# A change to a kernel

A Trainium2 kernel in raw Bass. Each change is traced through the code before it is run; then its result is given, and at the end why.

## The inputs

From the reference program:

~~~python
kernel_name = 'mk_decoder_postln_d1_seqx_r8_bbb4d6'
~~~

The reference program's inputs, by name, type and shape:

~~~text
x: float32 [16, 128, 128]
ctx_1024: float32 [16, 128, 128]
L0_attn_ln_gamma: float32 [128]
L0_attn_ln_beta: float32 [128]
L0_attn_w_qkv: float32 [128, 3072]
L0_attn_w_out: float32 [1024, 128]
L0_attn_b_out: float32 [128]
L0_ffn_gate_w: float32 [128, 8]
L0_ffn_gate_b: float32 [8]
L0_ffn_w1: float32 [8, 128, 512]
L0_ffn_b1: float32 [8, 512]
L0_ffn_w2: float32 [8, 512, 128]
L0_ffn_b2: float32 [8, 128]
L0_ffn_ln_g: float32 [128]
L0_ffn_ln_b: float32 [128]
~~~

## The kernel

This version passes the check below. Parts that the changes do not touch are left out, as marked.

~~~python
# ... lines 1 to 3 stand in the diff
F32 = mybir.dt.float32
F32R = mybir.dt.float32r
U32 = mybir.dt.uint32
ALU = mybir.AluOpType
ACT = mybir.ActivationFunctionType
AX = mybir.AxisListType
B, N, D = 16, 128, 128
H, HD = 16, 64
PAIRS = H // 2
QUADS = H // 4
E, F = 8, 512
FT = F // 128
CHUNK = 512
BLOCK = 512
NBLOCKS = B * N // BLOCK
TPB = BLOCK // N
WCOLS = E * F // B
EPS = 1e-5
INV_TEMP = 1.0 / 0.9
# ... lines 23 to 28 left out
def made(count, most):
    return min(count, most) if isinstance(count, int) else count
class Count:
    def __init__(self, register, times=1, plus=0):
        self.register, self.times, self.plus = register, times, plus
    def __add__(self, n):
        return Count(self.register, self.times, self.plus + n)
    def __sub__(self, n):
        return self + -n
    def __mul__(self, n):
        return Count(self.register, self.times * n, self.plus * n)
    __radd__, __rmul__ = __add__, __mul__
def at(n):
    if isinstance(n, int):
        return n
    value = n.register * n.times if n.times != 1 else n.register
    return value + n.plus if n.plus else value
class Turn:
    def __init__(self, i, parity):
        self.i, self.parity, self.b = i, parity, 2 * i + parity
    def has(self, k):
        return not isinstance(self.b, int) or 0 <= self.b + k < B
    def ring(self, k):
        return (self.parity + k) % 2
def turns(eng, iteration):
    for b in range(-3, 4):
        iteration(Turn(b // 2, b % 2))
    with eng.Fori(0, B // 2 - 4) as i:
        iteration(Turn(Count(i, 1, 2), 0))
# ... lines 58 to 63 stand in the diff
def decoder_kernel(nc, x, ctx_kv, ln_gamma, ln_beta, w_qkv, w_out, b_out, gate_w, gate_b,
                   w1, b1, w2, b2, ffn_g, ffn_b, rope, masks, out):
    with ExitStack() as stack:
        def sb(name, shape, dt=F32):
            return stack.enter_context(nc.sbuf_tensor(name, shape, dt))
        def sem(name):
            return stack.enter_context(nc.semaphore(name))
        gates_dram = nc.dram_tensor("gates_by_expert", (E, B * N), F32, kind="Internal").ap()
        ps = stack.enter_context(nc.psum_tensor("ps", [128, 8, 512], F32))
        proj_ps = [ps[:, 0, :], ps[:, 1, :]]
        turn_ps = ps[:, 2, :]
        score_ps = [ps[:, 3, :], ps[:, 4, :]]
# ... lines 76 to 85 stand in the diff
        ropes = sb("ropes", [128, 2, 2, HD])
        vec_rows = sb("vec_rows", [2 + E * FT, 128])
        vec_cols = sb("vec_cols", [128, 2 + E * FT])
        gamma, beta = vec_cols[:, 0:1], vec_cols[:, 1:2]
        bout_bc = sb("bout_bc", [128, D])
        gateb_bc = sb("gateb_bc", [128, E])
        ffng_bc = sb("ffng_bc", [128, D])
        ffnb_bc = sb("ffnb_bc", [128, D])
# ... lines 94 to 99 stand in the diff
        wout = sb("wout", [128, PAIRS, D])
        w_stage = sb("w_stage", [128, 2, 2, WCOLS])
        w_hi = sb("w_hi", [128, 2, E * F], F32R)
        w_lo = sb("w_lo", [128, 2, E * F], F32R)
        x_all = sb("x_all", [128, B, D])
# ... lines 105 to 130 left out
        x2T = sb("x2T", [128, B * N])
        x2T_hi = sb("x2T_hi", [128, B * N], F32R)
        x2T_lo = sb("x2T_lo", [128, B * N], F32R)
        wqkv_in = [x2T[:, c * CHUNK:(c + 1) * CHUNK] for c in range(4)] + [
            v_sb[:, 1, j * CHUNK:(j + 1) * CHUNK] for j in range(2)]
        g_f = [rope_cos[:, n, :] for n in range(2)]
        g_hi = wqkv_hi[:, 0:4, :]
        g_lo = wqkv_lo[:, 0:4, :]
# ... lines 139 to 141 left out
        logits = sb("logits", [128, B, E])
        top = sb("top", [128, B, 8])
        top_at = sb("top_at", [128, B, 8], U32)
        top_atf = sb("top_atf", [128, B, 2])
        pair_g = sb("pair_g", [128, 4, B])
        hot = sb("hot", [128, 2, B, E])
        gates = sb("gates", [128, B, E])
        gatesT = headsT[0:E, :, :, :].rearrange("p r a b -> p (r a b)")
# ... lines 150 to 152 left out
        class Norm:
# ... lines 154 to 162 left out
            def moments(self, dve, tiles, n):
# ... lines 164 to 171 left out
                dve.tensor_scalar(self.veps[:, 0:k], self.mv[:, :, 1], EPS, None,
                                  ALU.add).then_inc(self.s_veps, 1)
            def root(self, pool, n):
                pool.wait_ge(self.s_veps, at(n))
                k = self.rstd.shape[1]
                pool.tensor_tensor(self.rstd[:, :], self.veps[:, :], half[:, :].to_broadcast([128, k]),
                                   ALU.pow).then_inc(self.s_rstd, 1)
# ... lines 179 to 219 left out
        s_exp = sem("exp_made")
# ... lines 221 to 224 left out
        s_x2T_sb = sem("x2T_copied")
# ... lines 226 to 231 left out
        s_x2_lo = sem("x2_lo_made")
        s_w_lo = sem("w_lo_made")
        s_logits = sem("logits_made")
        s_gsteps = sem("gating_steps_done")
        s_gexp = sem("gate_exp_made")
        s_gatesT = sem("gates_transposed")
        s_gatesT_sb = sem("gatesT_copied")
        s_gates_out = sem("gates_stored")
        s_gbc = [sem(f"gates_bc_loaded_{e}") for e in range(E)]
        s_h = sem("hidden_made")
        s_gelu = sem("gelu_made")
        s_g_lo = sem("gelu_lo_made")
        s_oe = sem("expert_out_made")
        s_b2 = sem("b2_part_made")
        s_weighted = sem("expert_weighted")
        s_acc = sem("experts_summed")
# ... lines 248 to 253 left out
        def bcast(v):
            return v.rearrange("(a n) -> a n", a=1).to_broadcast([128, v.shape[0]])
        def store(sp, k):
            sp.wait_ge(s_res, at(k + 1))
            sp.dma_start(out[bass.ds(at(TPB * k), TPB)].rearrange("b p d -> p b d"), res).then_inc(s_out, 16)
        @block.sync
        def _(sp):
            sp.sem_inc(s_out, 16)
            x_t = x.rearrange("b p d -> p b d")
            sp.dma_start(x_all[:, 0:2, :], x_t[:, 0:2, :]).then_inc(s_x[0], 16)
            for c, col in enumerate(CHUNKS):
                sp.dma_start(wqkv_in[c], w_qkv[:, col:col + CHUNK]).then_inc(s_wqkv[c], 16)
            sp.dma_start(x_all[:, 2:B, :], x_t[:, 2:B, :]).then_inc(s_x[1], 16)
            others = [(bout_bc[:, :], bcast(b_out)), (wout[:, :, :], w_out.rearrange("(t p) d -> p t d", p=128)),
                      (cmask[:, :], masks[1]), (iota8[:, :], masks[2][:, 0:E]), (gateb_bc[:, :], bcast(gate_b)),
                      (ffng_bc[:, :], bcast(ffn_g)), (ffnb_bc[:, :], bcast(ffn_b)), (gatew[:, :], gate_w),
                      (b2_rows[:, :], b2)]
            assert 16 * len(others) == CONSTS
            for dst, src in others:
                sp.dma_start(dst, src).then_inc(s_const, 16)
            def iteration(t):
                if t.has(0):
                    r, b = t.ring(0), t.b
                    after(sp, s_w_lo, b - 1)
                    sp.dma_start(w_stage[:, r, 0, :],
                                 w1[at(t.i), :, r * WCOLS:(r + 1) * WCOLS]).then_inc(s_w[r], 16)
                    sp.dma_start(w_stage[:, r, 1, :].rearrange("p (f d) -> p f d", d=D),
                                 w2[at(t.i), r * 2 * 128:(r + 1) * 2 * 128, :].rearrange("(f p) d -> p f d", p=128)
                                 ).then_inc(s_w[r], 16)
                if t.has(-1):
                    r = t.ring(-1)
# ... lines 285 to 292 stand in the diff
                    after(sp, s_weighted, E * (k - 1) + e + 1)
                    sp.dma_start(gates_bc[:, e, :],
# ... lines 295 to 300 stand in the diff
            store(sp, NBLOCKS - 1)
            sp.wait_ge(s_out, 16 * (NBLOCKS + 1))
        @block.scalar
        def _(act):
            for dst, src in [(ident[:, :], masks[0]), (vec_rows[0:1, :], ln_gamma.rearrange("(a n) -> a n", a=1)),
                             (vec_rows[1:2, :], ln_beta.rearrange("(a n) -> a n", a=1)),
                             (vec_rows[2:2 + E * FT, :], b1.rearrange("e (f p) -> (e f) p", p=128))]:
# ... lines 308 to 310 left out
                act.wait_ge(s_wqkv[c], 16)
                act.activation(wqkv_hi[:, c, :], wqkv_in[c], ACT.Copy).then_inc(s_wqkv_hi, 1)
# ... lines 313 to 318 stand in the diff
                for h in range(4):
                    e = act.activation(probs[:, t, h, :], score_ps[t % 2][:, h * N:(h + 1) * N], ACT.Exp,
                                       bias=negmax[:, t, h:h + 1], accum_out=den[:, t, h:h + 1])
                e.then_inc(s_exp, 1)
            def probsT_copy(b, t):
                act.wait_ge(s_probsT, at(4 * b + t + 1))
                after(act, s_pv, 2 * b + t // 2)
# ... lines 326 to 331 left out
            def iteration(t):
# ... lines 333 to 343 left out
                if t.has(2):
                    after(act, s_proj, 6 * (b + 1))
# ... lines 346 to 351 stand in the diff
                if t.has(-1):
                    probsT_copy(b - 1, 3)
# ... lines 354 to 359 stand in the diff
                    rotT_copy(b + 1, t.ring(1), 0)
                if t.has(0):
                    exps(b, 2)
                if t.has(-2):
                    act.wait_ge(s_cneg, at(b - 1))
                    act.activation(cprobs[:, :], cdots[:, :], ACT.Exp, bias=cneg[:, 1:2], scale=CROSS_SCALE,
                                   accum_out=cden[:, 0:1]).then_inc(s_cexp, 1)
                if t.has(-3):
                    act.wait_ge(s_x2T, at(b - 2))
# ... lines 369 to 374 stand in the diff
                    rotT_copy(b + 1, t.ring(1), 1)
                if t.has(0):
# ... lines 377 to 380 left out
                if t.has(1):
                    after(act, s_pv, 2 * b)
# ... lines 383 to 385 left out
                                       ACT.Copy).then_inc(s_v, 1)
                if t.has(0):
# ... lines 388 to 408 stand in the diff
            def wqkv_low(c):
# ... lines 410 to 415 stand in the diff
                o = rot[:, c % 2, :].rearrange("p (h s j) -> p h s j", s=2, j=HD // 2)
                co = rope_cos[:, c % 2, :].rearrange("p (h s j) -> p h s j", s=2, j=HD // 2)
                si = rope_sin[:, c % 2, :].rearrange("p (h s j) -> p h s j", s=2, j=HD // 2)
                pool.tensor_tensor(o[:, :, 0, :], co[:, :, 0, :], si[:, :, 1, :], ALU.add)
                pool.tensor_tensor(o[:, :, 1, :], co[:, :, 1, :], si[:, :, 0, :], ALU.add).then_inc(s_rot, 1)
            def normalise(b, t):
                pool.wait_ge(s_rden, at(4 * b + t + 1))
                pool.tensor_tensor(probs[:, t, :, :], probs[:, t, :, :],
                                   rden[:, t, :].unsqueeze(2).to_broadcast([128, 4, N]),
                                   ALU.mult).then_inc(s_probs, 1)
            def iteration(t):
# ... lines 427 to 437 left out
                if t.has(2):
                    pool.wait_ge(s_xn, at(2 * (b + 3)))
                    pool.tensor_tensor(xn_lo[:, t.ring(2), :], xn_f[:, t.ring(2), :], xn_hi[:, t.ring(2), :],
                                       ALU.subtract).then_inc(s_xn_lo, 1)
                if t.has(-3):
                    pool.wait_ge(s_x2, at(b - 2))
                    pool.tensor_copy(x_all[:, bass.ds(at(b - 3), 1), :], x2[:, t.ring(-3), :].unsqueeze(1)).then_inc(s_x2_kept, 1)
# ... lines 445 to 448 left out
                if isinstance(b, int) and b == -3:
                    wqkv_low(1)
                if isinstance(b, int) and b == -2:
# ... lines 452 to 459 left out
                if t.has(-3):
                    pool.wait_ge(s_x2T_sb, at(2 * (b - 2)))
                    pool.tensor_tensor(x2T_lo[:, bass.ds(at((b - 3) * N), N)], x2T[:, bass.ds(at((b - 3) * N), N)],
                                       x2T_hi[:, bass.ds(at((b - 3) * N), N)], ALU.subtract).then_inc(s_x2_lo, 1)
                if t.has(1):
                    rotate(b + 1, 3)
                if t.has(3):
                    if isinstance(b, int) and b == -3:
                        pool.wait_ge(s_const, CONSTS)
                    pool.wait_ge(s_xc, at(b + 4))
                    pool.tensor_tensor(x_all[:, bass.ds(at(b + 3), 1), :], x_all[:, bass.ds(at(b + 3), 1), :],
                                       bout_bc[:, :].unsqueeze(1), ALU.add).then_inc(s_biased, 1)
                if t.has(0):
# ... lines 473 to 479 stand in the diff
                pool.tensor_tensor(acc, acc, weighted[e % 2], ALU.add).then_inc(s_acc, 1)
            def finish(k):
                norm_f.root(pool, k + 1)
                pool.wait_ge(s_z, at(4 * k + 4))
                pool.tensor_tensor(z2, z1, ffng_bc[:, :].unsqueeze(1).to_broadcast([128, TPB, D]),
                                   ALU.mult).then_inc(s_affine, 1)
                pool.wait_ge(s_affine, at(3 * k + 1))
                pool.tensor_tensor(z2, z2, ffnb_bc[:, :].unsqueeze(1).to_broadcast([128, TPB, D]),
                                   ALU.add).then_inc(s_affine, 1)
                pool.wait_ge(s_affine, at(3 * k + 2))
                pool.tensor_tensor(z2, z2, x_all[:, bass.ds(at(TPB * k), TPB), :], ALU.add).then_inc(s_affine, 1)
                norm_3.root(pool, k + 1)
            def block_of(k, first):
                for e in range(1, E):
                    if e == 2 and not first:
                        finish(k - 1)
                    sum_expert(k, e)
            block_of(0, True)
            with pool.Fori(0, NBLOCKS - 1) as k:
                block_of(Count(k, 1, 1), False)
# ... lines 500 to 505 stand in the diff
                after(dve, s_rot, 4 * b + c - 1)
                p = proj_ps[c % 2].rearrange("p (h j) -> p h j", j=HD)
                for kind, dst in ((COS, rope_cos), (SIN, rope_sin)):
                    table = ropes[:, c % 2, kind, :].unsqueeze(1).to_broadcast([128, CHUNK // HD, HD])
                    ins = dve.tensor_tensor(dst[:, c % 2, :].rearrange("p (h j) -> p h j", j=HD), p, table, ALU.mult)
                ins.then_inc(s_roped, 1)
# ... lines 512 to 515 left out
            def recip(b, t):
                dve.wait_ge(s_exp, at(4 * b + t + 1))
                dve.reciprocal(rden[:, t, :], den[:, t, :]).then_inc(s_rden, 1)
            def heads_copy(b, r, o):
                dve.wait_ge(s_pv, at(2 * b + o + 1))
                dve.tensor_copy(headsT[:, r, 4 * o:4 * o + 4, :].rearrange("p a b -> p (a b)"),
                                pv_ps).then_inc(s_heads, 1)
# ... lines 523 to 528 stand in the diff
                                  ALU.subtract).then_inc(s_wqkv_lo[0], 1)
            def iteration(t):
# ... lines 531 to 535 left out
                if t.has(-3):
                    dve.wait_ge(s_cross, at(b - 2))
                    dve.wait_ge(s_crden, at(b - 2))
                    dve.scalar_tensor_tensor(y2[:, :], small_ps, cden[:, 1:2], x1[:, t.ring(-3), :], ALU.mult,
                                             ALU.add).then_inc(s_y2, 1)
                    dve.wait_ge(s_y2, at(b - 2))
                    norm_2.moments(dve, [y2[:, :]], b - 2)
                if t.has(1):
# ... lines 544 to 549 stand in the diff
                    normed(norm_2, b - 2, x2[:, t.ring(-3), :], y2[:, :]).then_inc(s_x2, 1)
                if t.has(1):
# ... lines 552 to 554 left out
                if t.has(-2):
                    dve.wait_ge(s_dots, at(b - 1))
                    dve.tensor_tensor(cdots[:, :], small_ps, cmask[:, :], ALU.add).then_inc(s_cdots, 1)
                    dve.wait_ge(s_cdots, at(b - 1))
# ... lines 559 to 564 stand in the diff
                    heads_copy(b - 1, t.ring(-1), 1)
                if t.has(1):
                    rope_products(b + 1, 2)
                if t.has(3):
                    if isinstance(b, int):
                        dve.wait_ge(s_x[0 if b + 3 < 2 else 1], 16)
                    norm_x.moments(dve, [x_all[:, bass.ds(at(b + 3), 1), :].rearrange("p a d -> p (a d)")], b + 4)
# ... lines 572 to 575 left out
                if t.has(-1):
                    dve.wait_ge(s_attn, at(b))
                    dve.wait_ge(s_biased, at(b))
                    dve.tensor_tensor(y1[:, :], small_ps, x_all[:, bass.ds(at(b - 1), 1), :].rearrange("p a d -> p (a d)"),
# ... lines 580 to 585 stand in the diff
                    after(dve, s_turned, b + 2)
                    normed(norm_x, b + 4, xc[:, t.ring(3), :],
                           x_all[:, bass.ds(at(b + 3), 1), :].rearrange("p a d -> p (a d)")).then_inc(s_xc, 1)
                if t.has(-1):
                    normed(norm_1, b, x1[:, t.ring(-1), :], y1[:, :]).then_inc(s_x1, 1)
                if t.has(-2):
                    dve.wait_ge(s_cexp, at(b - 1))
# ... lines 593 to 598 stand in the diff
                    wqkv_low(0)
                if isinstance(b, int) and b == -2:
                    wqkv_low(2)
                    wqkv_low(4)
# ... lines 603 to 644 stand in the diff
                after(dve, s_acc, E * k + e - 1)
                dve.tensor_tensor(weighted[e % 2], oe_ps[e % 2], gates_bc[:, e, :], ALU.mult).then_inc(s_weighted, 1)
                if e == 0:
                    dve.wait_ge(s_weighted, at(E * k + 1))
                    dve.wait_ge(s_b2, at(k + 1))
                    after(dve, s_fin, k)
                    dve.tensor_tensor(acc, weighted[0], b2_ps, ALU.add).then_inc(s_acc, 1)
            def finish_stats(k):
                dve.wait_ge(s_fin, at(k + 1))
                norm_f.moments(dve, [fin_ps[:, n * N:(n + 1) * N] for n in range(TPB)], k + 1)
            def finish_norm(k):
                dve.wait_ge(norm_f.s_rstd, at(k + 1))
                for n in range(TPB):
                    dve.tensor_scalar(z1[:, n, :], fin_ps[:, n * N:(n + 1) * N], norm_f.mv[:, n, 0:1],
                                      norm_f.rstd[:, n:n + 1], ALU.subtract, ALU.mult).then_inc(s_z, 1)
            def finish_stats2(k):
                dve.wait_ge(s_affine, at(3 * k + 3))
                norm_3.moments(dve, [z2[:, n, :] for n in range(TPB)], k + 1)
            def finish_norm2(k):
                dve.wait_ge(norm_3.s_rstd, at(k + 1))
                dve.wait_ge(s_out, at(16 * (k + 1)))
                for n in range(TPB):
# ... lines 667 to 696 stand in the diff
            finish_norm(k)
            finish_stats2(k)
            finish_norm2(k)
        @block.tensor
        def _(pe):
            pe.wait_ge(s_first, 16 * 4)
            pe.transpose(probsT_ps[:, 0:2 + E * FT], vec_rows[:, :], ident[0:2 + E * FT, 0:2 + E * FT]).then_inc(s_vecT, 1)
            def project(b, r, c):
                if c == 0:
                    pe.wait_ge(s_xn_lo, at(b + 1))
                if c < 2:
                    after(pe, s_v, 2 * b + c - 1)
                else:
                    pe.wait_ge(s_roped, at(4 * b + c - 1))
                if isinstance(b, int) and b == 0:
# ... lines 712 to 716 left out
            def turned_copied(b):
                after(pe, s_x1ctxT_sb, made(b - 1, B))
                after(pe, s_xn, made(2 * (b + 3), 2 * B))
            def transpose_rot(b, c):
                pe.wait_ge(s_rot, at(4 * b + c + 1))
                after(pe, s_rotT_sb, 4 * b + c)
                if c == 0 and isinstance(b, int):
                    turned_copied(b - 1)
                if c == 1:
                    after(pe, s_x2T_sb, 2 * (b - 3))
                if c == 2:
                    after(pe, s_cprobsT_sb, b - 2)
                if c == 3:
                    turned_copied(b)
                for p in range(4):
                    ins = pe.transpose(turn_ps[:, p * N:(p + 1) * N], rot[:, c % 2, p * 128:(p + 1) * 128], ident[:, :])
                ins.then_inc(s_rotT, 1)
            def turn_three(t):
                b = t.b
                after(pe, s_rotT_sb, made(4 * b + 3, 4 * B))
                if isinstance(b, int):
                    after(pe, s_cprobsT_sb, made(b - 2, B))
                    turned_copied(b - 1)
                if t.has(-2):
                    pe.wait_ge(s_x1, at(b - 1))
                    pe.wait_ge(s_ctx[t.ring(-2)], at(16 * t.i))
                    pe.transpose(turn_ps[:, 0:N], x1[:, t.ring(-2), :], ident[:, :])
                    ins = pe.transpose(turn_ps[:, N:2 * N], ctx_in[:, t.ring(-2), :], ident[:, :])
                if t.has(2):
                    pe.wait_ge(s_xc, at(b + 3))
                    ins = pe.transpose(turn_ps[:, 2 * N:3 * N], xc[:, t.ring(2), :], ident[:, :])
                ins.then_inc(s_turned, 1)
            def scores(b, r, t):
                pe.wait_ge(s_rotT_sb, at(4 * b + (2 if t < 2 else 4)))
                after(pe, s_exp, 4 * b + t - 1)
                for j in range(4):
                    pair, side = head_of(t, j)
                    rows = slice(HD * side, HD * side + HD)
                    ins = pe.matmul(score_ps[t % 2][:, j * N:(j + 1) * N], rotT[rows, r, 0, pair, :],
                                    rotT[rows, r, 1, pair, :], start=True, stop=True)
                ins.then_inc(s_scores, 1)
            def transpose_probs(b, t):
                pe.wait_ge(s_probs, at(4 * b + t + 1))
                after(pe, s_probsT_sb, 4 * b + t)
                for j in range(4):
                    ins = pe.transpose(probsT_ps[:, j * N:(j + 1) * N], probs[:, t, j, :], ident[:, :])
                ins.then_inc(s_probsT, 1)
            def values(b, r, o):
                pe.wait_ge(s_probsT_sb, at(4 * b + 2 * o + 2))
                pe.wait_ge(s_v, at(2 * b + 2))
                after(pe, s_heads, 2 * b + o)
                for j in range(8):
# ... lines 769 to 771 left out
                    ins = pe.matmul(pv_ps[HD * side:HD * side + HD, (j // 2) * N:(j // 2 + 1) * N],
# ... lines 773 to 784 stand in the diff
                if t.has(-3):
                    pe.wait_ge(s_cprobsT_sb, at(b - 2))
                    after(pe, s_y1, made(b - 1, B))
# ... lines 788 to 790 left out
                if t.has(1):
# ... lines 792 to 797 stand in the diff
                    transpose_probs(b - 1, 3)
                if t.has(0):
                    transpose_rot(b, 3)
                if t.has(-2):
                    pe.wait_ge(s_x1ctxT_sb, at(b - 1))
                    after(pe, s_y2, b - 2)
# ... lines 804 to 809 stand in the diff
                    values(b - 1, t.ring(-1), 1)
# ... lines 811 to 815 left out
                if t.has(-1):
                    pe.wait_ge(s_heads, at(2 * b))
                    after(pe, s_cdots, b - 1)
                    if isinstance(b, int) and b == 1:
                        pe.wait_ge(s_const, CONSTS)
                    for p in range(PAIRS):
                        ins = pe.matmul(small_ps, headsT[:, t.ring(-1), p, :], wout[:, p, :], start=(p == 0),
                                        stop=(p == PAIRS - 1))
                    ins.then_inc(s_attn, 1)
                if t.has(-3):
                    pe.wait_ge(s_x2, at(b - 2))
                    after(pe, s_rotT_sb, made(4 * (b + 1) + 1, 4 * B))
# ... lines 828 to 833 stand in the diff
                if t.has(1):
# ... lines 835 to 837 left out
                if t.has(-2):
                    pe.wait_ge(s_cexp, at(b - 1))
# ... lines 840 to 907 stand in the diff
def shape_constants():
    import numpy as np
# ... lines 910 to 919 left out
def kernel(**inputs):
    import numpy as _np
    import concourse.bacc as _bacc
    from concourse import mybir as _mybir
    from concourse.bass_utils import run_bass_kernel_spmd as _run
# ... lines 925 to 930 left out
    args.append(nc.dram_tensor("out_0_dram", (B, N, D), F32, kind="ExternalOutput").ap())
# ... lines 932 to 934 left out
~~~

## The check

Each version is built for the chip and then run in the instruction-level simulator with its race detector on. The run must end, and the outputs must be finite and agree with the reference within bounds. A version can fail by a data race, a semaphore race, a deadlock, NaN or inf, wrong values, a read of memory that it has not written, or a refusal by the build. The simulator fills memory that was never written with NaN and refuses most reads of bytes that still belong to an earlier tile.

## Change 1, to the kernel above

~~~diff
--- before.py
+++ after.py
@@ -1,3 +1,4 @@
+import math
 from contextlib import ExitStack
 import concourse.bass as bass
 from concourse import mybir
@@ -58,6 +59,8 @@
         iteration(Turn(Count(i, 1, 2), 1))
     for b in range(B - 4, B + 3):
         iteration(Turn(b // 2, b % 2))
+def drained(b, slot):
+    return (b, slot) if isinstance(b, int) and b >= B else None
 def after(eng, sem, count):
     if not isinstance(count, int) or count > 0:
         eng.wait_ge(sem, at(count))
@@ -76,10 +79,12 @@
         probsT_ps = ps[:, 5, :]
         pv_ps = ps[:, 6, :]
         small_ps = ps[:, 7, 0:N]
-        h_ps = [ps[:, n, :] for n in range(4)]
+        h_ps = [ps[:, n, :] for n in (0, 1, 3, 6)]
         oe_ps = [ps[:, 4, :], ps[:, 5, :]]
-        b2_ps = ps[:, 6, :]
+        b2_ps = ps[:, 2, :]
         fin_ps = ps[:, 7, :]
+        logits_ps = [oe_ps[0], fin_ps]
+        gatesT_ps = [oe_ps[0], oe_ps[1], h_ps[3], fin_ps]
         ident = sb("ident", [128, 128])
         cmask = sb("cmask", [128, 128])
         iota8 = sb("iota8", [128, E])
@@ -94,6 +99,7 @@
         gatew = sb("gatew", [128, E])
         b2_rows = sb("b2_rows", [E, D])
         half = sb("half", [128, 1])
+        euler = sb("euler", [128, 1])
         hold = sb("hold", [128, 1])
         wqkv_hi = sb("wqkv_hi", [128, 6, CHUNK], F32R)
         wqkv_lo = sb("wqkv_lo", [128, 6, CHUNK], F32R)
@@ -285,8 +291,8 @@
                     after(sp, s_cross, t.b - 2)
                     sp.dma_start(ctx_in[:, r, :], ctx_kv[at(t.b - 1)]).then_inc(s_ctx[r], 16)
             turns(sp, iteration)
-            sp.wait_ge(s_gatesT_sb, TPB)
-            sp.dma_start(gates_dram, gatesT[:, :]).then_inc(s_gates_out, 16)
+            sp.wait_ge(s_gatesT_sb, 1)
+            sp.dma_start(gates_dram[:, 0:BLOCK], gatesT[:, 0:BLOCK]).then_inc(s_gates_out, 16)
             sp.wait_ge(s_gates_out, 16)
             def gates_of(k):
                 for e in range(E):
@@ -295,6 +301,9 @@
                                  gates_dram[e:e + 1, bass.ds(at(BLOCK * k), BLOCK)].to_broadcast([128, BLOCK])
                                  ).then_inc(s_gbc[e], 16)
             gates_of(0)
+            sp.wait_ge(s_gatesT_sb, NBLOCKS)
+            sp.dma_start(gates_dram[:, BLOCK:B * N], gatesT[:, BLOCK:B * N]).then_inc(s_gates_out, 16)
+            sp.wait_ge(s_gates_out, 32)
             with sp.Fori(0, NBLOCKS - 1) as k:
                 gates_of(Count(k, 1, 1))
                 store(sp, Count(k))
@@ -313,6 +322,17 @@
             wqkv_high(0)
             wqkv_high(1)
             act.wait_ge(s_vec, 1)
+            def gelu(k, s):
+                act.wait_ge(s_h, at(E * FT * k + s + 1))
+                after(act, s_g_lo, E * FT * k + s - 1)
+                after(act, s_oe, E * FT * k + s - 3)
+                b1_col = vec_cols[:, 2 + s:3 + s]
+                act.activation(g_f[s % 2], h_ps[s % 4], ACT.Gelu, bias=b1_col).then_inc(s_gelu, 1)
+                act.activation(g_hi[:, s % 4, :], h_ps[s % 4], ACT.Gelu, bias=b1_col).then_inc(s_gelu, 1)
+            early = {(B + 1, 2): 0, (B + 1, 3): 1, (B + 2, 0): 2, (B + 2, 1): 3, (B + 2, 3): 4}
+            def drain(b, slot):
+                if drained(b, slot) in early:
+                    gelu(0, early[b, slot])
             def exps(b, t):
                 act.wait_ge(s_negmax, at(4 * b + t + 1))
                 after(act, s_probsT, 4 * (b - 1) + t + 1)
@@ -346,6 +366,7 @@
                     for xn in (xn_f, xn_hi):
                         act.activation(xn[:, t.ring(2), :], turn_ps[:, 2 * N:3 * N], ACT.Identity, bias=beta,
                                        scale=gamma).then_inc(s_xn, 1)
+                drain(b, 0)
                 if isinstance(b, int) and b == -2:
                     for c in range(2, 6):
                         wqkv_high(c)
@@ -354,6 +375,7 @@
                 if t.has(0):
                     rotT_copy(b, t.ring(0), 3)
                     exps(b, 1)
+                drain(b, 1)
                 if t.has(0):
                     probsT_copy(b, 0)
                 if t.has(1):
@@ -369,6 +391,7 @@
                     for x2_turned in (x2T, x2T_hi):
                         act.activation(x2_turned[:, bass.ds(at((b - 3) * N), N)], turn_ps[:, 0:N],
                                        ACT.Copy).then_inc(s_x2T_sb, 1)
+                drain(b, 2)
                 if t.has(0):
                     probsT_copy(b, 1)
                 if t.has(1):
@@ -388,21 +411,13 @@
                     act.wait_ge(s_w[t.ring(0)], at(32 * (t.i + 1)))
                     act.activation(w_hi[:, :, bass.ds(at(b * WCOLS), WCOLS)], w_stage[:, t.ring(0), :, :],
                                    ACT.Copy).then_inc(s_w_hi, 1)
+                drain(b, 3)
             turns(act, iteration)
-            act.wait_ge(s_gsteps, GATE_DIFF)
-            act.activation(pair_g[:, 1, :], pair_g[:, 0, :], ACT.Exp).then_inc(s_gexp, 1)
-            def block_of(k):
+            for s in range(len(early), E * FT):
+                gelu(0, s)
+            with act.Fori(0, NBLOCKS - 1) as k:
                 for s in range(E * FT):
-                    act.wait_ge(s_h, at(E * FT * k + s + 1))
-                    after(act, s_g_lo, E * FT * k + s - 1)
-                    after(act, s_oe, E * FT * k + s - 3)
-                    b1_col = vec_cols[:, 2 + s:3 + s]
-                    act.activation(g_f[s % 2], h_ps[s % 4], ACT.Gelu, bias=b1_col).then_inc(s_gelu, 1)
-                    act.activation(g_hi[:, s % 4, :], h_ps[s % 4], ACT.Gelu,
-                                   bias=b1_col).then_inc(s_gelu, 1)
-            block_of(0)
-            with act.Fori(0, NBLOCKS - 1) as k:
-                block_of(Count(k, 1, 1))
+                    gelu(Count(k, 1, 1), s)
         @block.gpsimd
         def _(pool):
             pool.wait_ge(s_half, 1)
@@ -410,6 +425,11 @@
                 pool.wait_ge(s_wqkv_hi, c + 1)
                 pool.tensor_tensor(wqkv_lo[:, c, :], wqkv_in[c], wqkv_hi[:, c, :],
                                    ALU.subtract).then_inc(s_wqkv_lo[1], 1)
+            def gate_exp(part):
+                pool.wait_ge(s_gsteps, GATE_STEPS * part + GATE_DIFF)
+                n0, n1 = ROUTED[part]
+                pool.tensor_tensor(pair_g[:, 1, n0:n1], euler[:, :].to_broadcast([128, n1 - n0]), pair_g[:, 0, n0:n1],
+                                   ALU.pow).then_inc(s_gexp, 1)
             def rotate(b, c):
                 pool.wait_ge(s_roped, at(4 * b + c + 1))
                 after(pool, s_rotT, 4 * b + c - 1)
@@ -473,7 +493,10 @@
                     pool.wait_ge(s_w_hi, at(b + 1))
                     pool.tensor_tensor(w_lo[:, :, bass.ds(at(b * WCOLS), WCOLS)], w_stage[:, t.ring(0), :, :],
                                        w_hi[:, :, bass.ds(at(b * WCOLS), WCOLS)], ALU.subtract).then_inc(s_w_lo, 1)
+                if drained(b, 3) == (B, 3):
+                    gate_exp(0)
             turns(pool, iteration)
+            gate_exp(1)
             def sum_expert(k, e):
                 pool.wait_ge(s_weighted, at(E * k + e + 1))
                 pool.wait_ge(s_acc, at(E * k + e))
@@ -500,6 +523,7 @@
             finish(NBLOCKS - 1)
         @block.vector
         def _(dve):
+            dve.memset(euler[:, :], math.e)
             dve.memset(half[:, :], -0.5).then_inc(s_half, 1)
             def rope_products(b, c):
                 dve.wait_ge(s_proj, at(6 * b + c + 1))
@@ -523,6 +547,69 @@
             def normed(norm, n, dst, src):
                 dve.wait_ge(norm.s_rstd, at(n))
                 return dve.tensor_scalar(dst, src, norm.mv[:, 0, 0:1], norm.rstd[:, 0:1], ALU.subtract, ALU.mult)
+            def gate_step(n, ins):
+                ins.then_inc(s_gsteps, 1)
+                dve.wait_ge(s_gsteps, n)
+            def two_largest(part):
+                n, (n0, n1) = GATE_STEPS * part, ROUTED[part]
+                dve.wait_ge(s_logits, part + 1)
+                lg = logits[:, n0:n1, :]
+                gate_step(n + 1, dve.tensor_tensor(lg, logits_ps[part][:, n0 * E:n1 * E].rearrange("p (t e) -> p t e", e=E),
+                                                   gateb_bc[:, :].unsqueeze(1).to_broadcast([128, n1 - n0, E]), ALU.add))
+                gate_step(n + 2, dve.tensor_scalar(lg, lg, INV_TEMP, None, ALU.mult))
+                for t in range(n0, n1):
+                    ins = dve.max(top[:, t, :], logits[:, t, :])
+                gate_step(n + 3, ins)
+            def largest_experts(part):
+                n, (n0, n1) = GATE_STEPS * part, ROUTED[part]
+                gate_step(n + 4, dve.tensor_tensor(pair_g[:, 0, n0:n1], top[:, n0:n1, 1], top[:, n0:n1, 0], ALU.subtract))
+                for t in range(n0, n1):
+                    ins = dve.max_index(top_at[:, t, :], top[:, t, :], logits[:, t, :])
+                gate_step(n + 5, ins)
+                gate_step(n + 6, dve.tensor_copy(top_atf[:, n0:n1, :], top_at[:, n0:n1, 0:2]))
+            def gate_pair(part):
+                n, (n0, n1) = GATE_STEPS * part, ROUTED[part]
+                dve.wait_ge(s_gexp, part + 1)
+                d, e, g0, g1 = (pair_g[:, j, n0:n1] for j in range(4))
+                gate_step(n + 7, dve.tensor_scalar(d, e, 1.0, None, ALU.add))
+                gate_step(n + 8, dve.reciprocal(g0, d))
+                gate_step(n + 9, dve.tensor_tensor(g1, e, g0, ALU.mult))
+            def gates_of(part):
+                n, (n0, n1) = GATE_STEPS * part, ROUTED[part]
+                full = [128, n1 - n0, E]
+                for j in range(2):
+                    ins = dve.tensor_tensor(hot[:, j, n0:n1, :], iota8[:, :].unsqueeze(1).to_broadcast(full),
+                                            top_atf[:, n0:n1, j:j + 1].to_broadcast(full), ALU.is_equal)
+                gate_step(n + 10, ins)
+                for j in range(2):
+                    ins = dve.tensor_tensor(hot[:, j, n0:n1, :], hot[:, j, n0:n1, :],
+                                            pair_g[:, 2 + j, n0:n1].unsqueeze(2).to_broadcast(full), ALU.mult)
+                gate_step(n + 11, ins)
+                gate_step(n + 12, dve.tensor_tensor(gates[:, n0:n1, :], hot[:, 0, n0:n1, :], hot[:, 1, n0:n1, :], ALU.add))
+            def gates_copy(k):
+                dve.wait_ge(s_gatesT, at(k + 1))
+                dve.tensor_copy(gatesT[:, k * BLOCK:(k + 1) * BLOCK], gatesT_ps[k][0:E, :]).then_inc(s_gatesT_sb, 1)
+            def gelu_low(k, s):
+                dve.wait_ge(s_gelu, at(2 * (E * FT * k + s) + 2))
+                after(dve, s_oe, E * FT * k + s - 3)
+                dve.tensor_tensor(g_lo[:, s % 4, :], g_f[s % 2], g_hi[:, s % 4, :],
+                                  ALU.subtract).then_inc(s_g_lo, 1)
+            early = {(B + 1, 3): 0, (B + 2, 0): 1, (B + 2, 1): 2, (B + 2, 2): 3, (B + 2, 3): 4}
+            def drain(b, slot):
+                here = drained(b, slot)
+                if here == (B, 0):
+                    two_largest(0)
+                if here == (B, 1):
+                    largest_experts(0)
+                if here == (B + 1, 0):
+                    gate_pair(0)
+                if here == (B + 1, 1):
+                    gates_of(0)
+                if here == (B + 1, 3):
+                    for k in range(NBLOCKS - 1):
+                        gates_copy(k)
+                if here in early:
+                    gelu_low(0, early[here])
             def wqkv_low(c):
                 dve.wait_ge(s_wqkv_hi, c + 1)
                 dve.tensor_tensor(wqkv_lo[:, c, :], wqkv_in[c], wqkv_hi[:, c, :],
@@ -544,6 +631,7 @@
                     rope_products(b + 1, 0)
                 if t.has(0):
                     recip(b, 0)
+                drain(b, 0)
                 if t.has(0):
                     row_max(b, 1)
                 if t.has(-3):
@@ -559,6 +647,7 @@
                     dve.tensor_reduce(cneg[:, 0:1], cdots[:, :], AX.X, ALU.max, negate=True).then_inc(s_cmax, 1)
                     dve.wait_ge(s_cmax, at(b - 1))
                     dve.tensor_scalar(cneg[:, 1:2], cneg[:, 0:1], CROSS_SCALE, None, ALU.mult).then_inc(s_cneg, 1)
+                drain(b, 1)
                 if t.has(0):
                     row_max(b, 2)
                 if t.has(-1):
@@ -580,6 +669,7 @@
                                       ALU.add).then_inc(s_y1, 1)
                     dve.wait_ge(s_y1, at(b))
                     norm_1.moments(dve, [y1[:, :]], b)
+                drain(b, 2)
                 if t.has(0):
                     row_max(b, 3)
                 if t.has(3):
@@ -593,6 +683,7 @@
                     dve.reciprocal(cden[:, 1:2], cden[:, 0:1]).then_inc(s_crden, 1)
                 if t.has(0):
                     recip(b, 3)
+                drain(b, 3)
                 if isinstance(b, int) and b == -3:
                     dve.wait_ge(s_vecT, 1)
                     dve.tensor_copy(vec_cols[:, :], probsT_ps[:, 0:2 + E * FT]).then_inc(s_vec, 1)
@@ -603,42 +694,6 @@
                     dve.wait_ge(s_rope, 16)
                     dve.wait_ge(s_const, CONSTS)
             turns(dve, iteration)
-            steps = [0]
-            def step(ins):
-                ins.then_inc(s_gsteps, 1)
-                steps[0] += 1
-                dve.wait_ge(s_gsteps, steps[0])
-            dve.wait_ge(s_logits, 1)
-            step(dve.tensor_tensor(logits[:, :, :], b2_ps[:, 0:B * E].rearrange("p (t e) -> p t e", e=E),
-                                   gateb_bc[:, :].unsqueeze(1).to_broadcast([128, B, E]), ALU.add))
-            step(dve.tensor_scalar(logits[:, :, :], logits[:, :, :], INV_TEMP, None, ALU.mult))
-            for n in range(B):
-                ins = dve.max(top[:, n, :], logits[:, n, :])
-            step(ins)
-            step(dve.tensor_tensor(pair_g[:, 0, :], top[:, :, 1], top[:, :, 0], ALU.subtract))
-            assert steps[0] == GATE_DIFF
-            for n in range(B):
-                ins = dve.max_index(top_at[:, n, :], top[:, n, :], logits[:, n, :])
-            step(ins)
-            step(dve.tensor_copy(top_atf[:, :, :], top_at[:, :, 0:2]))
-            for j in range(2):
-                ins = dve.tensor_tensor(hot[:, j, :, :], iota8[:, :].unsqueeze(1).to_broadcast([128, B, E]),
-                                        top_atf[:, :, j:j + 1].to_broadcast([128, B, E]), ALU.is_equal)
-            step(ins)
-            dve.wait_ge(s_gexp, 1)
-            step(dve.tensor_scalar(pair_g[:, 0, :], pair_g[:, 1, :], 1.0, None, ALU.add))
-            step(dve.reciprocal(pair_g[:, 2, :], pair_g[:, 0, :]))
-            step(dve.tensor_tensor(pair_g[:, 3, :], pair_g[:, 1, :], pair_g[:, 2, :], ALU.mult))
-            for j in range(2):
-                ins = dve.tensor_tensor(hot[:, j, :, :], hot[:, j, :, :],
-                                        pair_g[:, 2 + j, :].unsqueeze(2).to_broadcast([128, B, E]), ALU.mult)
-            step(ins)
-            step(dve.tensor_tensor(gates[:, :, :], hot[:, 0, :, :], hot[:, 1, :, :], ALU.add))
-            assert steps[0] == GATES_MADE
-            def gates_copy(k):
-                dve.wait_ge(s_gatesT, at(k + 1))
-                dve.tensor_copy(gatesT[:, k * BLOCK:(k + 1) * BLOCK],
-                                (b2_ps, fin_ps)[k % 2][0:E, :]).then_inc(s_gatesT_sb, 1)
             def weigh(k, e):
                 dve.wait_ge(s_oe, at(E * FT * k + FT * (e + 1)))
                 dve.wait_ge(s_gbc[e], at(16 * (k + 1)))
@@ -667,30 +722,36 @@
                     ins = dve.tensor_scalar(res[:, n, :], z2[:, n, :], norm_3.mv[:, n, 0:1],
                                             norm_3.rstd[:, n:n + 1], ALU.subtract, ALU.mult)
                 ins.then_inc(s_res, 1)
-            def block_of(k, first):
+            def step(k, s):
+                gelu_low(k, s)
+                if s % FT == 2 and s > FT:
+                    weigh(k, s // FT - 1)
+            for s in range(len(early), E * FT):
+                step(0, s)
+                if s == 9:
+                    two_largest(1)
+                if s == 11:
+                    largest_experts(1)
+                if s == 13:
+                    gate_pair(1)
+                if s == 15:
+                    gates_of(1)
+                if s == 19:
+                    gates_copy(NBLOCKS - 1)
+            with dve.Fori(0, NBLOCKS - 1) as i:
+                k = Count(i, 1, 1)
                 for s in range(E * FT):
-                    dve.wait_ge(s_gelu, at(2 * (E * FT * k + s) + 2))
-                    after(dve, s_oe, E * FT * k + s - 3)
-                    dve.tensor_tensor(g_lo[:, s % 4, :], g_f[s % 2], g_hi[:, s % 4, :],
-                                      ALU.subtract).then_inc(s_g_lo, 1)
-                    if first and s < TPB:
-                        gates_copy(s)
-                    if s % FT == 2 and s > FT:
-                        weigh(k, s // FT - 1)
-                    if not first:
-                        if s == 2:
-                            weigh(k - 1, E - 1)
-                        if s == 9:
-                            finish_stats(k - 1)
-                        if s == 12:
-                            finish_norm(k - 1)
-                        if s == 17:
-                            finish_stats2(k - 1)
-                        if s == 20:
-                            finish_norm2(k - 1)
-            block_of(0, True)
-            with dve.Fori(0, NBLOCKS - 1) as k:
-                block_of(Count(k, 1, 1), False)
+                    step(k, s)
+                    if s == 2:
+                        weigh(k - 1, E - 1)
+                    if s == 9:
+                        finish_stats(k - 1)
+                    if s == 12:
+                        finish_norm(k - 1)
+                    if s == 17:
+                        finish_stats2(k - 1)
+                    if s == 20:
+                        finish_norm2(k - 1)
             k = NBLOCKS - 1
             weigh(k, E - 1)
             finish_stats(k)
@@ -773,12 +834,65 @@
                                     v_sb[:, r, h * HD:(h + 1) * HD], probsT[:, quad % 2, j // 2, :],
                                     start=True, stop=True)
                 ins.then_inc(s_pv, 1)
+            def hidden(k, s):
+                e, f = s // FT, s % FT
+                after(pe, s_gelu, 2 * (E * FT * k + s - 3))
+                if isinstance(k, int) and k == 0 and s == 3:
+                    pe.wait_ge(s_gatesT_sb, 3)
+                hi, lo = (w[:, 0, s * 128:(s + 1) * 128] for w in (w_hi, w_lo))
+                x_hi, x_lo = (a[:, bass.ds(at(BLOCK * k), BLOCK)] for a in (x2T_hi, x2T_lo))
+                pe.matmul(h_ps[s % 4], hi, x_hi, start=True, stop=False)
+                pe.matmul(h_ps[s % 4], hi, x_lo, start=False, stop=False)
+                pe.matmul(h_ps[s % 4], lo, x_hi, start=False, stop=True).then_inc(s_h, 1)
+            def expert_out(k, s):
+                e, f = s // FT, s % FT
+                pe.wait_ge(s_g_lo, at(E * FT * k + s + 1))
+                if f == 0:
+                    after(pe, s_weighted, E * k + e - 1)
+                    if isinstance(k, int) and k == 0 and e < 2:
+                        pe.wait_ge(s_gatesT_sb, e + 1)
+                hi, lo = (w[:, 1, s * 128:(s + 1) * 128] for w in (w_hi, w_lo))
+                pe.matmul(oe_ps[e % 2], hi, g_hi[:, s % 4, :], start=(f == 0), stop=False)
+                pe.matmul(oe_ps[e % 2], lo, g_hi[:, s % 4, :], start=False, stop=False)
+                pe.matmul(oe_ps[e % 2], hi, g_lo[:, s % 4, :], start=False, stop=(f == FT - 1)).then_inc(s_oe, 1)
+            def step(k, s):
+                hidden(k, s)
+                if s >= LAG:
+                    expert_out(k, s - LAG)
+                elif not isinstance(k, int):
+                    expert_out(k - 1, E * FT - LAG + s)
+            def router(part):
+                n0, n1 = ROUTED[part]
+                pe.wait_ge(s_x2T_sb, 2 * n1)
+                for n in range(n0, n1):
+                    ins = pe.matmul(logits_ps[part][:, n * E:(n + 1) * E], x2T[:, n * N:(n + 1) * N], gatew[:, :],
+                                    start=True, stop=True)
+                ins.then_inc(s_logits, 1)
+            def transpose_gates(k):
+                pe.wait_ge(s_gsteps, GATE_STEPS * (1 if TPB * k < ROUTED[0][1] else 2))
+                for n in range(TPB):
+                    ins = pe.transpose(gatesT_ps[k][0:E, n * N:(n + 1) * N], gates[:, TPB * k + n, :], ident[:, :])
+                ins.then_inc(s_gatesT, 1)
+            early = {(B + 1, 0): 0, (B + 1, 1): 1, (B + 1, 2): 2, (B + 2, 0): 3, (B + 2, 1): 4, (B + 2, 3): 5}
+            def drain(b, slot):
+                here = drained(b, slot)
+                if here == (B + 1, 0):
+                    pe.wait_ge(s_x2_lo, TPB)
+                    pe.wait_ge(s_w_lo, B)
+                if here == (B + 1, 3):
+                    for k in range(NBLOCKS - 1):
+                        transpose_gates(k)
+                if here in early:
+                    step(0, early[here])
             def iteration(t):
                 b = t.b
                 if t.has(0):
                     scores(b, t.ring(0), 0)
                 if t.has(-1):
                     values(b - 1, t.ring(-1), 0)
+                if drained(b, 0) == (B, 0):
+                    pe.wait_ge(s_exp, 4 * B)
+                    router(0)
                     transpose_probs(b - 1, 2)
                 if t.has(0):
                     transpose_rot(b, 2)
@@ -792,6 +906,7 @@
                     project(b + 1, t.ring(1), 1)
                 if t.has(-2) or t.has(2):
                     turn_three(t)
+                drain(b, 0)
                 if t.has(0):
                     scores(b, t.ring(0), 1)
                 if t.has(-1):
@@ -804,6 +919,7 @@
                     pe.matmul(small_ps, x1ctxT[:, 0, :], x1ctxT[:, 1, :], start=True, stop=True).then_inc(s_dots, 1)
                 if t.has(1):
                     project(b + 1, t.ring(1), 2)
+                drain(b, 1)
                 if t.has(0):
                     scores(b, t.ring(0), 2)
                 if t.has(-1):
@@ -828,6 +944,7 @@
                     if isinstance(b, int):
                         turned_copied(b)
                     pe.transpose(turn_ps[:, 0:N], x2[:, t.ring(-3), :], ident[:, :]).then_inc(s_x2T, 1)
+                drain(b, 2)
                 if t.has(0):
                     scores(b, t.ring(0), 3)
                     transpose_probs(b, 1)
@@ -840,68 +957,45 @@
                     after(pe, s_rotT_sb, made(4 * (b + 1) + 2, 4 * B))
                     after(pe, s_x2T_sb, 2 * (b - 2))
                     pe.transpose(turn_ps[:, 0:N], cprobs[:, :], ident[:, :]).then_inc(s_cprobsT, 1)
+                drain(b, 3)
             turns(pe, iteration)
-            pe.wait_ge(s_x2T_sb, 2 * B)
-            for n in range(B):
-                ins = pe.matmul(b2_ps[:, n * E:(n + 1) * E], x2T[:, n * N:(n + 1) * N], gatew[:, :], start=True, stop=True)
-            ins.then_inc(s_logits, 1)
-            pe.wait_ge(s_x2_lo, B)
-            pe.wait_ge(s_w_lo, B)
-            def hidden(k, s):
-                e, f = s // FT, s % FT
-                after(pe, s_gelu, 2 * (E * FT * k + s - 3))
-                hi, lo = (w[:, 0, s * 128:(s + 1) * 128] for w in (w_hi, w_lo))
-                x_hi, x_lo = (a[:, bass.ds(at(BLOCK * k), BLOCK)] for a in (x2T_hi, x2T_lo))
-                pe.matmul(h_ps[s % 4], hi, x_hi, start=True, stop=False)
-                pe.matmul(h_ps[s % 4], hi, x_lo, start=False, stop=False)
-                pe.matmul(h_ps[s % 4], lo, x_hi, start=False, stop=True).then_inc(s_h, 1)
-            def expert_out(k, s):
-                e, f = s // FT, s % FT
-                pe.wait_ge(s_g_lo, at(E * FT * k + s + 1))
-                if f == 0:
-                    after(pe, s_weighted, E * k + e - 1)
-                hi, lo = (w[:, 1, s * 128:(s + 1) * 128] for w in (w_hi, w_lo))
-                pe.matmul(oe_ps[e % 2], hi, g_hi[:, s % 4, :], start=(f == 0), stop=False)
-                pe.matmul(oe_ps[e % 2], lo, g_hi[:, s % 4, :], start=False, stop=False)
-                pe.matmul(oe_ps[e % 2], hi, g_lo[:, s % 4, :], start=False, stop=(f == FT - 1)).then_inc(s_oe, 1)
-            def transpose_gates(k):
-                if k == 0:
-                    pe.wait_ge(s_gsteps, GATES_MADE)
-                after(pe, s_gatesT_sb, k - 1)
-                for n in range(TPB):
-                    ins = pe.transpose((b2_ps, fin_ps)[k % 2][0:E, n * N:(n + 1) * N], gates[:, TPB * k + n, :], ident[:, :])
-                ins.then_inc(s_gatesT, 1)
             def transpose_sum(k):
                 pe.wait_ge(s_acc, at(E * (k + 1)))
                 for n in range(TPB):
                     ins = pe.transpose(fin_ps[:, n * N:(n + 1) * N], acc[:, n * N:(n + 1) * N], ident[:, :])
                 ins.then_inc(s_fin, 1)
-            def block_of(k, first):
+            def add_b2(k):
+                after(pe, s_acc, E * (k - 1) + 1)
+                pe.matmul(b2_ps, b2_rows[:, :], gatesT[:, bass.ds(at(BLOCK * k), BLOCK)], start=True,
+                          stop=True).then_inc(s_b2, 1)
+            for s in range(len(early), E * FT):
+                step(0, s)
+                if s == len(early):
+                    pe.wait_ge(s_x2T_sb, 2 * B)
+                    add_b2(0)
+                if s == 8:
+                    router(1)
+                if s == 18:
+                    transpose_gates(NBLOCKS - 1)
+            pe.wait_ge(s_x2_lo, B)
+            pe.wait_ge(s_gatesT_sb, NBLOCKS)
+            with pe.Fori(0, NBLOCKS - 1) as i:
+                k = Count(i, 1, 1)
                 for s in range(E * FT):
-                    hidden(k, s)
-                    if s >= 2:
-                        expert_out(k, s - 2)
-                    elif not first:
-                        expert_out(k - 1, E * FT - 2 + s)
-                    if first and s < TPB:
-                        transpose_gates(s)
+                    step(k, s)
                     if s == 4:
-                        pe.wait_ge(s_gatesT_sb, TPB)
-                        after(pe, s_acc, E * (k - 1) + 1)
-                        pe.matmul(b2_ps, b2_rows[:, :], gatesT[:, bass.ds(at(BLOCK * k), BLOCK)], start=True,
-                                  stop=True).then_inc(s_b2, 1)
-                    if s == 5 and not first:
+                        add_b2(k)
+                    if s == 6:
                         transpose_sum(k - 1)
-            block_of(0, True)
-            with pe.Fori(0, NBLOCKS - 1) as k:
-                block_of(Count(k, 1, 1), False)
             k = NBLOCKS - 1
-            expert_out(k, E * FT - 2)
-            expert_out(k, E * FT - 1)
+            for s in range(E * FT - LAG, E * FT):
+                expert_out(k, s)
             transpose_sum(k)
+LAG = 3
 CONSTS = 16 * 9
+ROUTED = [(0, B - TPB), (B - TPB, B)]
+GATE_STEPS = 12
 GATE_DIFF = 4
-GATES_MADE = 12
 _INS = ['x', 'ctx_1024', 'L0_attn_ln_gamma', 'L0_attn_ln_beta', 'L0_attn_w_qkv', 'L0_attn_w_out', 'L0_attn_b_out',
         'L0_ffn_gate_w', 'L0_ffn_gate_b', 'L0_ffn_w1', 'L0_ffn_b1', 'L0_ffn_w2', 'L0_ffn_b2', 'L0_ffn_ln_g',
         'L0_ffn_ln_b']
~~~

### Trace

1. Hunks in order.
- `import math`; a module-level `drained(b, slot)`, giving a tuple only for an int `b >= B`.
- PSUM map: `h_ps` moves to banks 0, 1, 3, 6; `b2_ps` to bank 2; `logits_ps` = banks 4, 7; `gatesT_ps` = banks 4, 5, 6, 7.
- New `euler`, [128, 1] float32.
- Sync: gates stored in two parts on `s_gates_out` (16, then 32), waiting on `s_gatesT_sb` 1, then `NBLOCKS`.
- Scalar: `gelu` becomes a helper, five steps issued through `drain`; the Exp on `pair_g` is removed.
- Pool: `gate_exp(part)` uses `pow` on `euler` and increments `s_gexp`.
- Vector: memset of `euler`; gating split into parts of 12 steps on `s_gsteps`; `gelu_low`; `drain` calls; block 0 peeled from the loop.
- Tensor: `hidden`, `expert_out`, `router`, `transpose_gates` moved up; `drain` calls; an inserted `if` near the top of `iteration`; `LAG = 3`; `transpose_sum` at s == 6.
- Constants: `ROUTED` = [(0, 12), (12, 16)], `GATE_STEPS` 12, `GATE_DIFF` 4.

2. `drained`. For b = 0..15, or a `Count`, it returns None. For b = 16, 17, 18 it returns `(b, slot)`. `turns` runs ints -3..3, then Counts in the `Fori`, then ints 12..18. So every `drain` does nothing until b = 16. The `Fori` body compares None with a tuple, giving False, which is legal Python.

3. `euler`. `dve.memset(euler[:, :], math.e)` carries no increment; the memset of `half` after it does. Is `euler` complete when Pool reads it? Pool first reads it after `pool.wait_ge(s_gsteps, 4)`, raised by a VectorE instruction dozens of instructions later. The Trainium skill states that VectorE's queue is strict FIFO, and many waited VectorE instructions lie between. Operands are SBUF on Pool, with the same `ALU.pow` form as `root`. Legal.

4. The inserted `if` in PE's `iteration`. Before the change:
`if t.has(-1): values(b - 1, t.ring(-1), 0)` followed, at the same indentation, by `transpose_probs(b - 1, 2)`.
After it:
`if t.has(-1):` / `values(b - 1, t.ring(-1), 0)` / `if drained(b, 0) == (B, 0):` / `pe.wait_ge(s_exp, 4 * B)` / `router(0)` / `transpose_probs(b - 1, 2)`.
The new `if` stands at the level of `if t.has(-1)`, so the unchanged line `transpose_probs(b - 1, 2)` now belongs to the new `if`. Is it still executed for every b - 1? By step 2 the condition holds only at b = 16. At b = 1..15, Counts included, the transpose of quad 2 is not emitted.

5. Is quad 2 transposed elsewhere? The printed calls are `transpose_probs(b - 1, 3)` under `has(-1)` and `transpose_probs(b, 1)` under `has(0)`. Quad 0's call must be in omitted lines of the passing code. Those lines are unchanged, and the passing kernel increments `s_probsT` once per quad: `probsT_copy(b, t)` waits on `4 * b + t + 1`, and `transpose_probs` gives one increment per call. A second hidden call for quad 2 would have broken that count in the passing version. So quad 2 has no other call.

6. Counts by hand, batch 0. In iteration 0 PE emits quads 0 and 1, so `s_probsT` is 2 at most. ScalarE copies both and `s_probsT_sb` reaches 2, which is what `values(0, ring, 0)` needs (`4*0 + 0 + 2`).
In iteration 1 PE runs `scores(1, r, 0)` and `values(0, r, 0)`, then skips quad 2. Later, after `scores(1, r, 1)`, it reaches `transpose_probs(0, 3)`: `pe.wait_ge(s_probs, 4)` and `after(pe, s_probsT_sb, 3)`.
The third increment of `s_probsT_sb` comes from `probsT_copy(0, 2)` on ScalarE, which starts with `act.wait_ge(s_probsT, 3)`. The third increment of `s_probsT` would have to come from PE. The next transposing call on PE is `transpose_probs(0, 3)` itself, standing behind its wait for 3.

7. Could ScalarE do the copy of quad 3 first and raise the semaphore? `probsT_copy(b - 1, 3)` waits for `s_probsT` 4, a higher value, and ScalarE's stream is in order. Could another instruction increment `s_probsT`? The only printed increment is in `transpose_probs`. PE holds `s_probsT` at 2, and ScalarE cannot pass 3. The cycle is PE → `s_probsT_sb` 3 → ScalarE → `s_probsT` 3 → PE. It uses ints only (b = 1) and does not depend on timing. PE may even stop sooner, if an earlier wait of iteration 1 depends on ScalarE work queued behind that copy; the outcome is equally a stall.

8. Does anything break before b = 1? In iterations -3..0, `drain` does nothing, and the remapped banks (`h_ps`, `b2_ps`, `logits_ps`) are untouched by attention code. The startup differs only by the `euler` memset. No new race is possible there. A premature read of stale `probsT` quad 2 is also barred: `values(0, r, 1)` waits for `s_probsT_sb` 4.

9. Build-time faults. `LAG`, `ROUTED` and `GATE_STEPS` are module globals set before the kernel is called. `logits_ps[1]` is sliced at columns 96..128 of bank 7, in bounds. `gatesT_ps[k][0:E, :]` is [8, 512], matching the `gatesT` slice. `euler` adds 4 payload bytes per partition. The broadcast operands keep matching shapes ([128, 12] and [128, 4]). PE writes PSUM only, and Pool touches none. Nothing here is refused.

10. Remaining places, briefly. `router(0)` writes bank 4 after `s_exp` 64, so score reads are over. `b2_ps` on bank 2 at block 0 waits for `s_x2T_sb` 32, after the last `turn_ps` read. `gatesT_ps[3]` on bank 7 waits for `s_gsteps` 24, after part 1's logits were read. `hidden(0, 3)` waits for `s_gatesT_sb` 3 before reusing bank 6. `expert_out` with e < 2 waits for e + 1 before banks 4 and 5. These close, but are never reached.

11. Weighing. The missing `transpose_probs(b - 1, 2)` for b = 1..15 leaves `s_probsT` at 2 while ScalarE needs 3 and PE needs ScalarE's copy. This is certain on every schedule and is met in iteration 1, long before any drain code. The forecast is a hang.

Verdict before the run: it deadlocks (chance of passing: 3 in 100).

### Result

The version deadlocked.

~~~text
DeadlockException: Deadlock detected!
simulate(): machine quiescent with 8 timeline(s) still parked — deadlock:
  Core 0: ACT waits for PE, PE waits for ACT.
  The program has branches, so an instruction said to be still to come may never run.
  Core 0: ACT is stuck at I-332 (EventSemaphore, just before kernel.py:346): probs_transposed (Sem140) is 2 and must be >= 3. PE I-3716 (Matmult, kernel.py:823) would add 1, but comes 11 instructions after I-3703, where PE is stuck; 28 more instructions would add to it.
  Core 0: PE is stuck at I-3703 (EventSemaphore, just before kernel.py:808): rotT_copied (Sem166) is 6 and must be >= 7. ACT I-335 (Activation, kernel.py:350) would add 1, but comes 2 instructions after I-332, where ACT is stuck; 33 more instructions would add to it.
  Core 0: SP is stuck at I-80 (DMACopy, kernel.py:284): w_lo_made (Sem181) is 1 and must be >= 2. PL I-1504 (TensorTensor, kernel.py:494) would add 1, but comes 16 instructions after I-1478, where PL is stuck; 8 more instructions would add to it.
  Core 0: PL is stuck at I-1478 (TensorTensor, kernel.py:443): rden_made (Sem154) is 4 and must be >= 5. DVE I-2154 (Reciprocal, kernel.py:542) would add 1, but DVE is stuck at it; 35 more instructions would add to it.
  Core 0: DVE is stuck at I-2154 (Reciprocal, kernel.py:542): exp_made (Sem168) is 4 and must be >= 5. ACT I-341 (Activation, kernel.py:340) would add 1, but comes 7 instructions after I-332, where ACT is stuck; 35 more instructions would add to it.
~~~

## Trying a fix

Steps 4 to 7 found this. ACT waits in probsT_copy(0, 2) for probs_transposed 3 and reads 2; PE, as step 7 allowed, stops sooner, in turn_three at b = 1, where rotT_copied must reach 4 * 1 + 3 = 7 and the next copy stands behind ACT's wait.

~~~diff
--- before.py
+++ after.py
@@ -891,8 +891,8 @@
                 if t.has(-1):
                     values(b - 1, t.ring(-1), 0)
+                    transpose_probs(b - 1, 2)
                 if drained(b, 0) == (B, 0):
                     pe.wait_ge(s_exp, 4 * B)
                     router(0)
-                    transpose_probs(b - 1, 2)
                 if t.has(0):
                     transpose_rot(b, 2)
~~~

Quad 2 is again transposed for every batch under t.has(-1), so s_probsT reaches 3 and both waits clear. router(0) still runs once, at b = 16, after s_exp 64, whose exps belong to iteration 15. The drain code now runs for the first time. Its printed waits and bank reuse close when recounted, but storage shared in left-out lines, such as that of gates_bc or acc, could hide a race. That risk is moderate. Chance of passing: 82 in 100.

The patched version passed the check.

The pass confirms that returning `transpose_probs(b - 1, 2)` to `if t.has(-1):` cures the stall, and that the early drain code holds in the check; no hunk of it was tested alone, and the patched version was not run on a chip. The patch adds no wait and gives up no part of the change. The forecast's "whose exps belong to iteration 15" rests on left-out lines for quad 3. No printed line shows another place to mend.

## Why change 1 failed

A Python line belongs to the nearest open block at its indentation, so an `if` inserted above an unchanged line can take that line over. Before the change `if t.has(-1):` stood over both `values` and the quad 2 transpose, and that transpose gave `s_probsT` one of its four increments per batch. ACT's wait of `4 * b + t + 1` counts on all four. A chip would hang too: the Trainium skill's page on debugging hangs lists an unsatisfiable set of semaphore waits as a cause (not run).

The trace in hindsight. Step 4 decided it. Step 6 is false in "it reaches `transpose_probs(0, 3)`": PE stops earlier, in `turn_three`. Step 7 is false in "The cycle is PE → `s_probsT_sb` 3": PE's leg of the cycle is its wait on `s_rotT_sb`, though the step closes ACT's side rightly and its last sentence allows a sooner stop. Step 8 is false in calling the remapped banks "untouched by attention code": banks 0 to 4, 6 and 7 also hold `proj_ps`, `turn_ps`, `score_ps`, `pv_ps` and `small_ps`; what holds is that the new users of these banks do nothing in iterations -3 to 0. Step 1 is false in "block 0 peeled from the loop": VectorE's block 0 stood before its `Fori` already, as `block_of(0, True)`. Step 5 inferred quad 0's call from left-out lines; the deadlock message's count of 2 agrees. The first run never reached step 10's bank hand-overs; the patched version runs through them and passes.

To carry over. When a new `if` is inserted just above an unchanged line inside an existing block, check which condition that line now belongs to, and count the semaphore increments it gave on each trip.
